# A change to a kernel

A Trainium2 kernel in raw Bass. Each change is traced through the code before it is run; then its result is given, and at the end why.

## The inputs

The reference program's inputs, by name, type and shape:

~~~text
L0_attn_hidden_states: float32 [8, 256, 256]
L0_attn_w_qkv: float32 [256, 768]
L0_attn_b_qkv: float32 [768]
L0_attn_w_proj: float32 [256, 256]
L0_attn_b_proj: float32 [256]
L0_ffn_router_w: float32 [256, 64]
L0_ffn_router_bias: float32 [64]
L0_ffn_wg: float32 [64, 256, 64]
L0_ffn_wu: float32 [64, 256, 64]
L0_ffn_wd: float32 [64, 64, 256]
L0_ffn_swg: float32 [2, 256, 256]
L0_ffn_swu: float32 [2, 256, 256]
L0_ffn_swd: float32 [2, 256, 256]
L1_attn_W_in: float32 [9248, 256]
L1_attn_conv_w: float32 [512, 1, 4]
L1_attn_conv_b: float32 [512]
L1_attn_A_log: float32 [32]
L1_attn_D_param: float32 [512]
L1_attn_dt_bias: float32 [32]
L1_attn_W_out: float32 [256, 512]
L1_ffn_W0: float32 [1024, 256]
L1_ffn_bias0: float32 [1024]
L1_ffn_W1: float32 [256, 1024]
L1_ffn_bias1: float32 [256]
~~~

## The kernel

This version passes the check below. Parts that the changes do not touch are left out, as marked.

~~~python
from contextlib import ExitStack
import concourse.bass as bass
from concourse import mybir
F32 = mybir.dt.float32
F32R = mybir.dt.float32r
BF16 = mybir.dt.bfloat16
F16 = mybir.dt.float16
ALU = mybir.AluOpType
ACT = mybir.ActivationFunctionType
AX = mybir.AxisListType
P = 128
D = 256
KD = D // P
B, S = 8, 256
NT = B * S // P
TOK = B * S
EPS = 1e-5
NH, HD = 16, 16
FE, TOPK = 64, 4
BIG = 3.0e38
SH, SHD, SN = 32, 16, 128
# ... lines 22 to 24 left out
NCH = TOK // CHUNK
TPC = CHUNK // P
# ... lines 27 to 30 left out
class Chip:
    def __init__(self, nc):
        self.nc, self.count = nc, 0
        self.bank, self.held, self.kept = 0, [[], []], 0
    def next_stage(self):
        self.bank = 1 - self.bank
# ... lines 37 to 51 left out
    def memory(self, ctx):
        def sb(name, shape, dt=F32):
            self.count += 1
            return ctx.enter_context(self.nc.sbuf_tensor(f"{name}_{self.count}", shape, dt))
        def pb(name, shape):
            self.count += 1
            return ctx.enter_context(self.nc.psum_tensor(f"{name}_{self.count}", shape, F32))
        return sb, pb
# ... lines 60 to 81 left out
VW = 2 * HD
FRONT = NT // NCH
FSEQS = FRONT // 2
def stage_front(chip, x, xh, xl, ident, vpad, qk_dram, stack, consts, ins):
    nc = chip.nc
    chip.next_stage()
    NB = 2 * KD
    STEPS = NCH * NB
    PARTBUFS = 3
    with ExitStack() as ctx:
        sb, pb = chip.memory(ctx)
# ... lines 93 to 106 left out
        turned = [pb(f"turned{n}", [P, KD, S]) for n in range(2)]
        pq = [pb(f"pq{n}", [P, CHUNK]) for n in range(3)]
        pv = [pb(f"pv{n}", [P, D]) for n in range(2)]
# ... lines 110 to 121 left out
        def tiles(g):
            return slice(g * FRONT, (g + 1) * FRONT)
# ... lines 124 to 127 left out
        with nc.Block() as block:
            @block.sync
            def _(sp):
# ... lines 131 to 140 left out
                for n in range(STEPS):
# ... lines 142 to 153 left out
                for m in range(STEPS - PARTBUFS, STEPS):
# ... lines 155 to 262 left out
            def _(dve):
# ... lines 264 to 295 left out
                def keep(t):
# ... lines 297 to 302 left out
                    for odd in range(2):
                        at = odd * (VW + HD)
                        last = nc.vector.tensor_tensor(pairs[:, :, at:at + HD], heads(pv[t % 2][:], odd),
# ... lines 306 to 327 left out
HALF = NH // 2
UNITS = 2 * B
# ... lines 330 to 335 left out
S_BANKS, T_BANKS = 3, 2
# ... lines 337 to 343 left out
NE = 64
RAWS = 1 + SHARED
FIRST_HIGH, FIRST_LOW = 2 - HALF, 14
EARLY_NORMS = 2
Y_STATS, Y_MEASURE, X_STATS, X_MEASURE = 5, 8, 10, 12
Y_SCALE, ROWS = 9, 13
def chunk_at(block, first):
    g, at = divmod(block - first, 4)
    return g if at == 0 and 0 <= g < EARLY_NORMS else None
def measure(nc, link, norms, kind, tiles):
    moments = norms["moments"]
    for i in tiles:
        last = nc.vector.bn_aggr(moments[:, kind, i, :], norms["stats"][:, kind, i, :])
    link(last)
    part = slice(tiles.start, tiles.stop)
    nc.vector.tensor_scalar(norms["negmean"][:, kind, part], moments[:, kind, part, 0], -1.0, None, ALU.mult)
    return nc.vector.tensor_scalar(norms["var"][:, kind, part], moments[:, kind, part, 1], EPS, None, ALU.add)
def spread(nc, link, norms, kind, tiles):
    part = slice(tiles.start, tiles.stop)
    rstd = norms["rstd"][:, kind, part]
    link(nc.gpsimd.tensor_tensor(rstd, norms["var"][:, kind, part], norms["power"][:], ALU.pow))
    return nc.gpsimd.tensor_tensor(norms["shift"][:, kind, part], norms["negmean"][:, kind, part], rstd, ALU.mult)
# ... lines 366 to 368 left out
def load_stack(sp, qk_dram, stack, in_loaded, u):
    seq, k = u // 2, u % 2
    for side in range(2):
        for run in RUNS:
            r, z, at = run[side]
            src = qk_dram[side, k, seq, at:at + z - r, :, :]
            sp.dma_start(stack[r * HD:z * HD, u % ROOM, side, :, :].rearrange("p j l -> p (j l)"),
                         src.rearrange("r (c j) l -> (r c) (j l)", c=HD)).then_inc(in_loaded[u % ROOM], 16)
def stage_attention(chip, x, vpad, qk_dram, stack, consts, router, y, rows, norms, ident, blank, fill, xs_clear, ins):
    nc = chip.nc
    chip.next_stage()
    STEPS = UNITS * HALF
    LOADS = 2 * len(RUNS)
    with ExitStack() as ctx:
        sb, pb = chip.memory(ctx)
# ... lines 384 to 393 left out
        ps = [pb(f"ps{n}", [P, 512]) for n in range(S_BANKS)]
        pst = [pb(f"pst{n}", [P, 512]) for n in range(T_BANKS)]
        po = [pb(f"po{n}", [P, 2, S]) for n in range(2)]
        misc = pb("misc", [P, 512])
# ... lines 398 to 410 left out
        def tiles(g):
            return range(g * TPC, (g + 1) * TPC)
# ... lines 413 to 420 left out
        with nc.Block() as block:
            @block.sync
            def _(sp):
# ... lines 424 to 427 left out
                def place(u):
                    sp.wait_ge(max_split, u + 1)
                    for part in range(PARTS):
                        row = stack[SHIFT + part:SHIFT + part + 1, u % ROOM, 0, :, :]
                        sp.dma_start(row.rearrange("p j (t l) -> p (j t) l", l=P),
                                     short[:, part, :]).then_inc(shift_loaded[u % 2], 16)
# ... lines 434 to 440 left out
                for name in ("bias", "sums", "places"):
# ... lines 442 to 453 left out
            def _(pool):
# ... lines 455 to 473 left out
                for u in range(UNITS + 2):
# ... lines 475 to 481 left out
                    if g is not None:
                        part = slice(g * TPC, (g + 1) * TPC)
                        pool.wait_ge(y_scaled, g + 1)
                        nc.gpsimd.tensor_tensor(flat(x[:, part, :]), flat(x[:, part, :]), flat(y[:, part, :]),
# ... lines 486 to 491 left out
            def _(pe):
                pe.wait_ge(loaded, 6 * 16)
                pe.wait_ge(ones_set, 2)
                def scores(n):
# ... lines 496 to 501 left out
                    dst = ps[n % S_BANKS]
                    nc.tensor.matmul(dst[:, 0:P], q[:, 0:P], k[:, 0:P], start=True, stop=True)
                    nc.tensor.matmul(dst[:, P:3 * P], q[:, P:S], k, start=True, stop=True,
                                     skip_group_check=True).then_inc(scored, 1)
                def scores_turned(n):
# ... lines 507 to 513 left out
                    nc.tensor.matmul(dst[:, 0:S], k[:, 0:P], q, start=True, stop=False, skip_group_check=True)
                    nc.tensor.matmul(dst[:, 0:P], identb[:], mask[:], start=False, stop=True,
                                     skip_group_check=True)
                    nc.tensor.matmul(dst[:, S:3 * P], k[:, P:S], q[:, P:S], start=True, stop=False,
                                     skip_group_check=True)
                    nc.tensor.matmul(dst[:, S:3 * P], identb[:], mask[:], start=False, stop=True,
                                     skip_group_check=True).then_inc(turned, 1)
                def values(u):
# ... lines 522 to 525 left out
                    for odd in range(2):
                        for m, (lo, col) in enumerate(((0, 0), (P, S))):
                            for side in range(2):
                                for g in range(QUADS):
                                    h = k * HALF + 2 * g + odd
                                    left_side = (vpad[:, 2 * seq + m, h * VW:(h + 1) * VW], ones[:, odd, :])[side]
                                    last = nc.tensor.matmul(
# ... lines 533 to 535 left out
                                        skip_group_check=True)
# ... lines 537 to 545 left out
                def project(seq):
# ... lines 547 to 550 left out
                    for t in range(2):
                        for k in range(KD):
                            last = nc.tensor.matmul(misc[:, t * D:(t + 1) * D], oT[:, seq % 2, k, t * P:(t + 1) * P],
                                                    wproj[:, k, :], start=(k == 0), stop=(k == KD - 1),
                                                    skip_group_check=True)
                    last.then_inc(projected, 1)
                for i in range(-LEAD * HALF, LAST_ADD):
                    n = i + LEAD * HALF
                    if n < STEPS:
                        scores(n)
                    if 0 <= i < STEPS:
# ... lines 562 to 571 left out
            def _(act):
# ... lines 573 to 587 left out
                for i in range(-LEAD * HALF, STEPS + 2 * HALF):
                    n = i + LEAD * HALF
                    if 0 <= i < STEPS:
# ... lines 591 to 607 left out
            def _(dve):
                def maxima(n):
# ... lines 610 to 614 left out
                    src, dst = ps[n % S_BANKS], masked[:, n % 2, :]
# ... lines 616 to 632 left out
                def add(seq):
                    dve.wait_ge(projected, seq + 1)
                    nc.vector.tensor_tensor(y[:, 2 * seq:2 * seq + 2, :], misc[:].rearrange("p (t n) -> p t n", n=D),
                                            bproj[:].unsqueeze(1).broadcast_to([P, 2, D]), ALU.add
# ... lines 637 to 642 left out
                def block_norms(at):
                    seq = (at - Y_STATS) // 2
                    if (at - Y_STATS) % 2 == 0 and 0 <= seq < 2 * EARLY_NORMS:
# ... lines 646 to 649 left out
                    g = chunk_at(at, Y_MEASURE)
                    if g is not None:
                        measure(nc, link, norms, OF_Y, tiles(g)).then_inc(y_measured, 1)
                    g = chunk_at(at, X_STATS)
                    if g is not None:
                        dve.wait_ge(x_added, g + 1)
                        for m in tiles(g):
                            last = nc.vector.bn_stats(norms["stats"][:, OF_X, m, :], x[:, m, :])
                        link(last)
                    g = chunk_at(at, X_MEASURE)
                    if g is not None:
                        measure(nc, link, norms, OF_X, tiles(g)).then_inc(x_measured, 1)
                dve.wait_ge(loaded, 6 * 16)
                for i in range(-LEAD * HALF, LAST_ADD + 1):
                    n = i + LEAD * HALF
                    if n < STEPS:
                        maxima(n)
                    u = i // HALF - 2
                    if i % HALF == AT_BLOCK and 0 <= u < UNITS:
                        for half in range(2):
                            invert(u, half)
                        normalise(u)
                        block_norms(u + 2)
                    if i % HALF == AT_BLOCK + 1 and FIRST_LOW <= i // HALF < FIRST_LOW + RAWS:
                        low(i // HALF - FIRST_LOW)
# ... lines 675 to 684 stand in the diff
SLOT_TILES = NE + OVER
SLOT_ROWS = SLOT_TILES * P
BLANK = 8
BLANKS = SLOT_TILES // BLANK
QUAD = 4
SWIRL = 1
NQ = SLOT_TILES // QUAD
COPIES = 3 * QUAD
DEEP = 3
AHEAD = 4
IN_FLIGHT = 2
WEXP = D + P
U32 = mybir.dt.uint32
I32 = mybir.dt.int32
def stage_moe(chip, begun, router, spare, x, rows, norms, xh, xl, y, ident, xs, ys, t, ins):
    with ExitStack() as same:
        ahead = {"weights": chip.memory(same)[0]("weights", [P, NE, WEXP])}
    ahead["xg"] = rows[:, 0:DEEP * QUAD, :].rearrange("p (n s) d -> p n s d", s=QUAD)
    ahead["rest"] = flat(rows[:, DEEP * QUAD:, :])
    ahead["x_loaded"] = [chip.kept_sem("x_loaded") for _ in range(DEEP)]
    ahead["w_loaded"] = [chip.kept_sem("w_ahead") for _ in range(AHEAD)]
    with ExitStack() as room:
        chip.memory(room)[0]("held", [P, AHEAD * QUAD, WEXP])
        stage_route(chip, x, rows, norms, xh, xl, y, ident, xs, t, ahead, router, ins)
    begun.close()
    with ExitStack() as room:
        chip.memory(room)[0]("taken", [P, NE, WEXP])
        stage_slots(chip, spare, ident, xs, ys, ahead, t, ins)
def quad_rows(dram, g):
    return dram[g * QUAD * P:(g + 1) * QUAD * P, :].rearrange("(p s) d -> p s d", s=QUAD)
def load_quad(sp, xs, ahead, g):
    sp.dma_start(ahead["xg"][:, g % DEEP, :, :], quad_rows(xs, g)).then_inc(ahead["x_loaded"][g % DEEP], 16)
def load_experts(sp, ahead, ins, q, done):
    sp.dma_start(ahead["weights"][:, q * QUAD:(q + 1) * QUAD, :], ins["expert_quads"][q, :, :, :]).then_inc(done, 16)
# ... lines 719 to 725 stand in the diff
    with ExitStack() as ctx:
        sb, pb = chip.memory(ctx)
        logit = sb("logit", [P, NT, NE])
        ranked = sb("ranked", [P, NT, NE + TOPK])
        best = sb("best", [P, NT, 8])
        left = sb("left", [P, NT, NE + TOPK])
        chosen = sb("chosen", [P, NT, NE], BF16)
        expd = sb("expd", [P, NT, NE])
        moved = sb("moved", [P, NT, NE])
        place = sb("place", [P, NT, NE])
        last4 = sb("last4", [P, NT, 8])
        top = sb("top", [P, NT])
        total = sb("total", [P, NT])
        inv = sb("inv", [P, NT])
        count_i = sb("count_i", [P, NE], I32)
        tiles_i = sb("tiles_i", [P, NE], I32)
        scan = sb("scan", [P, 2, 2 * NE])
        table = sb("table", [P, PARTIES + 1, 4, NE])
        row = sb("row", [P, 6, NE])
        until = sb("until", [P, PARTIES, NE])
        before = sb("before", [P, PARTIES, NE])
        own = sb("own", [P, 2])
        own_i = sb("own_i", [P, 2], I32)
        spot = sb("spot", [P, 3, NT, TOPK], U32)
        gate = sb("gate", [P, 2, CHUNK])
# ... lines 751 to 757 stand in the diff
        acc = [pb(f"acc{n}", [P, 2, D]) for n in range(2)]
        turned = [acc[0][:], acc[1][:], pg[0][:].rearrange("p (k l) -> p k l", l=S)]
        logits = [bank[:, 0:TPC * NE].rearrange("p (i e) -> p i e", e=NE) for bank in (pu, pg[1])]
        chain, pool_link = chip.sem("router_chain"), chip.sem("pool_link")
        var_ready, rstd_ready, y_scaled = chip.sem("var_ready"), chip.sem("rstd_ready"), chip.sem("y_scaled")
        xn_ready, xn_turned = chip.sem("xn_ready"), chip.sem("xn_turned")
        hi_ready, lo_ready, logits_out = chip.sem("hi_ready"), chip.sem("lo_ready"), chip.sem("logits_out")
        logits_done = chip.sem("logits_done")
        shifted, exp_done = chip.sem("shifted"), chip.sem("exp_done")
        chosen_done, ranks_done = chip.sem("chosen_done"), chip.sem("ranks_done")
        owner_found, owner_turned, owner_out = (chip.sem(n) for n in ("owner_found", "owner_turned", "owner_out"))
        slots_ready, scattered = chip.sem("slots_ready"), [chip.kept_sem("scattered") for _ in range(IN_FLIGHT)]
        gate_done, up_done, silu_done = chip.sem("gate_done"), chip.sem("up_done"), chip.sem("silu_done")
        prod_done, hi_done, lo_done = chip.sem("prod_done"), chip.sem("hi_done"), chip.sem("lo_done")
        down_done, y_out = chip.sem("down_done"), chip.sem("y_out")
        def tiles(g):
            return slice(g * TPC, (g + 1) * TPC)
        def normed(kind, g):
            return NORM_ORDER.index((kind, g)) + 1
        with nc.Block() as block:
# ... lines 778 to 786 left out
            def _(pool):
# ... lines 788 to 792 left out
                for g in range(EARLY_NORMS, NCH):
                    deviations(OF_Y, g)
                for g in range(NCH):
                    pool.wait_ge(slots_ready, g + 1)
                    for i in range(g * TPC, (g + 1) * TPC):
                        for k in range(TOPK):
                            n = i * TOPK + k
                            if n == BEFORE_ROWS:
                                for late in range(EARLY_NORMS, NCH):
# ... lines 802 to 808 left out
            def _(pe):
                def turn(g):
                    for b in (2 * g, 2 * g + 1):
                        if g >= EARLY_NORMS:
                            pe.wait_ge(xn_ready, b - 2 * EARLY_NORMS + 1)
                        if b >= len(turned):
                            pe.wait_ge(lo_ready, b - len(turned) + 1)
                        for n in range(2):
                            for k in range(KD):
                                last = nc.tensor.transpose(turned[b % len(turned)][:, k, n * P:(n + 1) * P],
                                                           rows[:, 2 * b + n, k * P:(k + 1) * P], ident[:])
                        last.then_inc(xn_turned, 1)
                parts = [(a, w, k) for k in range(KD) for a, w in ((xh, wh), (xh, wl), (xl, wh))]
                def score(g):
                    if g >= 2:
                        pe.wait_ge(logits_out, g - 1)
                    for i in range(TPC):
                        if i % 2 == 0:
                            pe.wait_ge(lo_ready, 2 * g + i // 2 + 1)
                        t0 = (g * TPC + i) * P
                        for m, (a, w, k) in enumerate(parts):
                            last = nc.tensor.matmul(logits[g % 2][:, i, :], a[:, k, t0:t0 + P], w[:, k, :],
# ... lines 831 to 853 stand in the diff
                    rank(g)
# ... lines 855 to 862 stand in the diff
                turn(3)
                score(3)
                place_chunk(2)
                place_chunk(3)
                pe.wait_ge(logits_out, NCH)
                def hidden(bank, s, col, c, done):
                    tok = bass.ts(c, CHUNK)
                    terms = [(w, a, k) for k in range(KD) for w, a in ((sh, xh), (sh, xl), (sl, xh))]
                    for m, (w, a, k) in enumerate(terms):
                        last = nc.tensor.matmul(bank[:], w[:, s, col + k * P:col + (k + 1) * P], a[:, k, tok],
                                                start=(m == 0), stop=(m == len(terms) - 1))
                    last.then_inc(done, 1)
                def down(c, s):
                    pe.wait_ge(lo_done, c * SHARED + (s + 1))
                    if s == 0:
                        after(pe, y_out, c)
                    for i in range(TPC):
                        for m, (a, w) in enumerate(((hh, sh), (hh, sl), (hl, sh))):
                            last = nc.tensor.matmul(acc[i // 2][:, i % 2, :], a[:, s % 2, i * P:(i + 1) * P],
                                                    w[:, s, 2 * D:3 * D], start=(s == 0 and m == 0 and i % 2 == 0),
                                                    stop=(s == SHARED - 1 and m == 2), skip_group_check=True)
# ... lines 884 to 898 left out
                nc.tensor.matmul(pn[0:1, 2 * P:3 * P], own[:, 0:1], ident[:], start=True, stop=True,
                                 skip_group_check=True).then_inc(owner_turned, 1)
                down(NOW - 1, SHARED - 1)
            @block.scalar
            def _(act):
# ... lines 904 to 920 left out
                    for b in (2 * g, 2 * g + 1):
                        high_part(b)
                high_parts(0)
                high_parts(1)
                scale_y(2)
                scale_y(3)
                fill_rows(2)
                high_parts(2)
                fill_rows(3)
                high_parts(3)
                def take(c):
                    act.wait_ge(down_done, (c + 1) * SHARED)
                    for n in range(2):
                        last = nc.scalar.activation(y[:, c * TPC + 2 * n:c * TPC + 2 * n + 2, :], acc[n][:], ACT.Copy)
                    last.then_inc(y_out, 1)
                for n in range(STEPS):
                    act.wait_ge(gate_done, n + 1)
                    if n >= 2:
                        act.wait_ge(prod_done, n - 1)
                    nc.scalar.activation(gate[:, n % 2, :], pg[n % 2][:], ACT.Silu).then_inc(silu_done, 1)
                    act.wait_ge(prod_done, n + 1)
# ... lines 942 to 948 stand in the diff
                        take(n // SHARED - 1)
                take(NOW - 1)
            @block.vector
            def _(dve):
                link = linker(dve, chain)
                def statistics(src, kind, g):
                    for i in range(g * TPC, (g + 1) * TPC):
                        last = nc.vector.bn_stats(norms["stats"][:, kind, i, :], src[:, i, :])
                    link(last)
                    measure(nc, link, norms, kind, range(g * TPC, (g + 1) * TPC)).then_inc(var_ready, 1)
                def add(g):
                    dve.wait_ge(y_scaled, g - EARLY_NORMS + 1)
                    link(nc.vector.tensor_tensor(flat(x[:, tiles(g), :]), flat(x[:, tiles(g), :]),
                                                 flat(y[:, tiles(g), :]), ALU.add))
                def low_parts(g):
                    for b in range(2 * g, 2 * g + 2):
                        dve.wait_ge(hi_ready, b + 1)
                        nc.vector.tensor_tensor(xl[:, :, b * S:(b + 1) * S], turned[b % len(turned)],
                                                xh[:, :, b * S:(b + 1) * S].bitcast(F32),
                                                ALU.subtract).then_inc(lo_ready, 1)
                def choose(g):
                    dve.wait_ge(logits_done, g + 1)
                    link(nc.vector.tensor_tensor(ranked[:, tiles(g), 0:NE], logits[g % 2],
                                                 bias[:].unsqueeze(1).broadcast_to([P, TPC, NE]), ALU.add))
                    nc.vector.tensor_copy(logit[:, tiles(g), :], logits[g % 2]).then_inc(logits_out, 1)
                    for i in range(g * TPC, (g + 1) * TPC):
                        last = nc.vector.max(best[:, i, :], ranked[:, i, :])
                    link(last)
                    for i in range(g * TPC, (g + 1) * TPC):
                        last = nc.vector.match_replace(left[:, i, :], best[:, i, :], ranked[:, i, :], -BIG)
                    link(last)
                    nc.vector.tensor_tensor(chosen[:, tiles(g), :], ranked[:, tiles(g), 0:NE], left[:, tiles(g), 0:NE],
                                            ALU.not_equal).then_inc(chosen_done, 1)
                def set_tables():
                    nc.vector.memset(table[:, 0, N_SEEN:N_LIMIT, :], 0.0)
                    nc.vector.memset(table[:, 0, N_LIMIT, :], float(P))
                    link(nc.vector.tensor_copy(table[:, 0, N_BASE, :], places[:, 0:NE]))
# ... lines 986 to 992 stand in the diff
                    nc.vector.tensor_tensor(here, old[:, N_BASE, :], old[:, N_SEEN, :], ALU.add)
                    link(nc.vector.tensor_scalar(count_i[:], new[:, N_SEEN, :], P - 1.0, None, ALU.add))
                    link(nc.vector.tensor_scalar(tiles_i[:], count_i[:], 7, None, ALU.logical_shift_right))
                    link(nc.vector.tensor_scalar(new[:, N_OVER, :], tiles_i[:], -1.0, 0.0, ALU.add, ALU.max))
                    nc.vector.tensor_scalar(new[:, N_LIMIT, :], new[:, N_OVER, :], float(P), float(P), ALU.mult, ALU.add)
                    nc.vector.tensor_tensor(more, new[:, N_OVER, :], old[:, N_OVER, :], ALU.subtract)
                    link(nc.vector.tensor_tensor(scan[:, 0, NE:], new[:, N_OVER, :], old[:, N_OVER, :], ALU.subtract))
                    for m in range(6):
                        a, b = scan[:, m % 2, :], scan[:, (m + 1) % 2, :]
                        link(nc.vector.tensor_tensor(b[:, NE:], a[:, NE:], a[:, NE - 2 ** m:2 * NE - 2 ** m], ALU.add))
                    start = 0.0 if n == 0 else until[:, n - 1, NE - 1:NE]
                    link(nc.vector.tensor_scalar(until[:, n, :], scan[:, 0, NE:], start, None, ALU.add))
                    link(nc.vector.tensor_tensor(ahead, until[:, n, :], new[:, N_OVER, :], ALU.subtract))
                    link(nc.vector.tensor_scalar(ahead, ahead, float(P), float((NE - 1) * P), ALU.mult, ALU.add))
                    link(nc.vector.tensor_tensor(gap, ahead, old[:, N_BASE, :], ALU.subtract))
                    if n + 1 < PARTIES:
# ... lines 1009 to 1017 stand in the diff
                    link(nc.vector.tensor_tensor(moved[:, part, :], ranks, every(limit), ALU.is_ge))
                    link(nc.vector.tensor_tensor(moved[:, part, :], moved[:, part, :], every(gap), ALU.mult))
                    link(nc.vector.scalar_tensor_tensor(moved[:, part, :], ranks, 1.0, moved[:, part, :],
                                                        ALU.add, ALU.add))
                    link(nc.vector.tensor_tensor(moved[:, part, :], moved[:, part, :], every(here), ALU.add))
                    link(nc.vector.tensor_tensor(place[:, part, :], moved[:, part, :], chosen[:, part, :], ALU.mult))
                    for i in range(g * TPC, (g + 1) * TPC):
                        last = nc.vector.max(last4[:, i, :], place[:, i, :])
                    link(last)
                    spots = [spot[:, n, part, :] for n in range(3)]
                    link(nc.vector.tensor_scalar(slots[:, part, :], last4[:, part, 0:TOPK], -1.0, None, ALU.add))
                    link(nc.vector.tensor_scalar(spots[1], slots[:, part, :], 7, SWIRL, ALU.logical_shift_right,
                                                 ALU.logical_shift_left))
                    link(nc.vector.tensor_tensor(spots[0], slots[:, part, :], spots[1], ALU.add))
                    link(nc.vector.tensor_scalar(spots[0], spots[0], P - 1, 2, ALU.bitwise_and,
                                                 ALU.logical_shift_left))
                    nc.vector.tensor_scalar(spots[1], slots[:, part, :], 7, QUAD - 1, ALU.logical_shift_right,
                                            ALU.bitwise_and)
                    link(nc.vector.tensor_scalar(spots[2], slots[:, part, :], 9, 9, ALU.logical_shift_right,
                                                 ALU.logical_shift_left))
                    link(nc.vector.tensor_tensor(spots[0], spots[0], spots[1], ALU.bitwise_or))
                    nc.vector.tensor_tensor(slots[:, part, :], spots[0], spots[2], ALU.bitwise_or
# ... lines 1040 to 1043 left out
                    link(nc.vector.tensor_scalar(own_i[:, 0:1], own[:, 1:2], 0.0, None, ALU.add))
                    link(nc.vector.tensor_scalar(own_i[:, 1:2], own_i[:, 0:1], NE - 1, None, ALU.bitwise_and))
                    nc.vector.tensor_copy(own[:, 0:1], own_i[:, 1:2]).then_inc(owner_found, 1)
                def step(n):
                    dve.wait_ge(silu_done, n + 1)
                    dve.wait_ge(up_done, n + 1)
                    if n >= 2:
                        dve.wait_ge(lo_done, n - 1)
                        dve.wait_ge(hi_done, n - 1)
                    nc.vector.tensor_tensor(prod[:, n % 2, :], gate[:, n % 2, :], pu[:], ALU.mult).then_inc(prod_done, 1)
                    dve.wait_ge(hi_done, n + 1)
                    if n >= 2:
                        dve.wait_ge(down_done, n - 1)
                    nc.vector.tensor_tensor(hl[:, n % 2, :], prod[:, n % 2, :], hh[:, n % 2, :].bitcast(F32),
                                            ALU.subtract).then_inc(lo_done, 1)
                statistics(y, OF_Y, 2)
                nc.vector.memset(ranked[:, :, NE:], BIG)
                link(nc.vector.memset(scan[:], 0.0))
                set_tables()
                low_parts(0)
                low_parts(1)
# ... lines 1065 to 1099 stand in the diff
                        link(nc.vector.tensor_tensor(moved[:], moved[:], expd[:], ALU.mult))
                        link(nc.vector.tensor_reduce(share[:, :, k], moved[:], AX.X, ALU.add))
                dve.wait_ge(owner_turned, 1)
                nc.vector.tensor_copy(owner[:], pn[0:1, 2 * P:3 * P]).then_inc(owner_out, 1)
def stage_slots(chip, spare, ident, xs, ys, ahead, t, ins):
    nc = chip.nc
    chip.next_stage()
    owner = t["owner"]
    with ExitStack() as ctx:
        sb, pb = chip.memory(ctx)
        xg, weights = ahead["xg"], ahead["weights"]
        xT = sb("xT", [P, 2, QUAD, D])
        gate = sb("gate", [P, 2, QUAD * P])
        hT = ahead["rest"].rearrange("p (n c) -> p n c", n=2)
        copies = sb("copies", [P, COPIES, WEXP])
        yg = [spare[:, n, 0:QUAD * D].rearrange("p (s d) -> p s d", d=D) for n in range(2)]
        pt = [pb(f"pt{n}", [P, 2, D]) for n in range(2)]
        pgu = [pb(f"pgu{n}", [P, QUAD * P]) for n in range(2)]
        py = [[pb(f"py{n}{k}", [P, QUAD, P]) for k in range(KD)] for n in range(2)]
        w_loaded = ahead["w_loaded"] + [chip.sem("w_loaded") for _ in range(AHEAD, NE // QUAD)]
        x_loaded = ahead["x_loaded"]
# ... lines 1121 to 1261 left out
def stage_mid(chip, x, y, xh, xl, ys, moe, t, ident, ins):
# ... lines 1263 to 1267 left out
    with ExitStack() as ctx:
        sb, pb = chip.memory(ctx)
# ... lines 1270 to 1290 left out
        turned = [pb(f"turned{n}", [P, KD, S]) for n in range(2)]
        pin = [pb(f"pin{n}", [P, CHUNK]) for n in range(3)]
        pv = [pb(f"pv{n}", [P, CHUNK]) for n in range(2)]
        pt = pb("pt", [P, NT, SH])
# ... lines 1295 to 1321 left out
        def tiles(g):
            return slice(g * TPC, (g + 1) * TPC)
# ... lines 1324 to 1329 left out
        with nc.Block() as block:
# ... lines 1331 to 1393 left out
            def _(pe):
# ... lines 1395 to 1440 left out
                def late_down(n):
# ... lines 1442 to 1445 left out
                    for i in range(TPC):
                        for m, (a, w) in enumerate(((hh, sh), (hh, sl), (hl, sh))):
                            last = nc.tensor.matmul(acc[i // 2][:, i % 2, :], a[:, i * P:(i + 1) * P],
                                                    w[:, s, 2 * D:3 * D], start=(s == 0 and m == 0 and i % 2 == 0),
                                                    stop=(s == SHARED - 1 and m == 2), skip_group_check=True)
# ... lines 1451 to 1605 left out
            def _(dve):
# ... lines 1607 to 1701 left out
                nc.vector.scalar_tensor_tensor(ld_tok[:], soft[:], -1.0,
                                               rate[:].unsqueeze(1).broadcast_to([P, NT, SH]), ALU.mult, ALU.mult
# ... lines 1704 to 1710 left out
def stage_ssm(chip, x, xh, xl, y, ys, moe, ident, ins):
    with ExitStack() as outer:
# ... lines 1713 to 1729 left out
        with ExitStack() as joint:
            sb, pb = chip.memory(joint)
# ... lines 1732 to 1734 left out
            shared = {
# ... lines 1736 to 1738 left out
                "banks": [pb(f"joint{n}", [P, CHUNK]) for n in range(JOINT)],
# ... lines 1740 to 1747 left out
PER = 2 * GROUPS
# ... lines 1749 to 1751 left out
BPC = CHUNK // S
# ... lines 1753 to 1764 left out
def stage_ssm_heads(chip, x, xh, xl, y, t, shared, ins):
# ... lines 1766 to 1772 left out
    with ExitStack() as ctx:
        sb, pb = chip.memory(ctx)
# ... lines 1775 to 1793 left out
        pcb = [pb(f"pcb{n}", [P, CHUNK]) for n in range(2)]
        py = [pb(f"py{n}", [P, CHUNK]) for n in range(2)]
        pstate = pb("pstate", [P, B * SHD])
# ... lines 1797 to 1814 left out
        def sums(head):
# ... lines 1816 to 1821 left out
        with nc.Block() as block:
            @block.sync
            def _(sp):
# ... lines 1825 to 1842 left out
                for n in range(HEAD_STEPS):
# ... lines 1844 to 1848 left out
                    sp.dma_start(cumrow[:, n % CUMS, :], row.broadcast_to([P, CHUNK])
# ... lines 1850 to 1863 left out
                for half in range(2):
                    part = slice(half * PER // 2, (half + 1) * PER // 2)
                    sp.dma_start(shared["ffn_raw"][:, part, :], ins["ffn_w"][:, part, :]
                                 ).then_inc(shared["raw_loaded"][half], 16)
            @block.gpsimd
            def _(pool):
# ... lines 1870 to 1875 left out
                def split(b, j):
# ... lines 1877 to 1880 left out
                    nc.gpsimd.tensor_tensor(wh[:, j, :], wraw[:, i % 2, :], none[:].broadcast_to([P, WCOL]),
# ... lines 1882 to 1885 left out
                def values(b, j):
                    h = ORDER[j]
                    at = h % 2 * SHD
                    nc.gpsimd.tensor_copy(padded[:, j, :, at:at + SHD], val[:, b, :, h * SHD:(h + 1) * SHD]
# ... lines 1890 to 1911 left out
            def _(pe):
# ... lines 1913 to 1919 left out
                def states(i):
# ... lines 1921 to 1927 left out
                    for k in range(KD):
                        last = nc.tensor.matmul(pstate[:], wraw[:, i % 2, k * P:(k + 1) * P],
                                                sums(b * PER + ORDER[j])[:, k * P:(k + 1) * P],
# ... lines 1931 to 1950 left out
                def outputs(n):
# ... lines 1952 to 1960 left out
                    for i in range(TPC):
                        for g in range(GROUPS):
                            last = nc.tensor.matmul(
# ... lines 1964 to 1966 left out
                                start=(not odd and i == 0), stop=(odd == 1), skip_group_check=True)
                    for q in range(BPC):
                        at = (c * BPC + q) * 2 * SHD
                        for g in range(GROUPS):
                            head = b * PER + ORDER[odd * GROUPS + g]
                            last = nc.tensor.matmul(
                                bank[g * 32:(g + 1) * 32, q * S + P:(q + 1) * S],
                                sums(head)[:, at:at + 2 * SHD], cS[:, (n - GROUPS + 1 + g) % KEEP, q, :],
                                start=False, stop=(odd == 1), skip_group_check=True)
# ... lines 1976 to 2005 left out
            def _(act):
# ... lines 2007 to 2022 left out
                for q in range(B):
                    n = q * KD
                    act.wait_ge(summed, n + 1)
                    at = slice(q * SHD, (q + 1) * SHD)
                    src = psum[n % len(psum)][:].rearrange("p (h d) -> p h d", d=SHD)
                    nc.scalar.activation(early[:, :, at], src[:, 0:EARLY, :], ACT.Copy)
                    nc.scalar.activation(late[:, :, at], src[:, EARLY:SH, :], ACT.Copy).then_inc(sums_out[0], 1)
# ... lines 2030 to 2036 left out
            def _(dve):
                def decayed_values(q):
# ... lines 2039 to 2043 left out
                    nc.vector.tensor_tensor(dst, src, by.unsqueeze(3).broadcast_to([P, NC, PER, SHD]),
                                            ALU.mult).then_inc(decayed, 1)
                def keep_sums(q):
                    n = q * KD + 1
                    dve.wait_ge(summed, n + 1)
                    at = slice(P + q * SHD, P + (q + 1) * SHD)
                    src = psum[n % len(psum)][:].rearrange("p (h d) -> p h d", d=SHD)
                    nc.vector.tensor_copy(early[:, :, at], src[:, 0:EARLY, :])
                    nc.vector.tensor_copy(late[:, :, at], src[:, EARLY:SH, :]).then_inc(sums_out[1], 1)
                def keep_states(i):
# ... lines 2054 to 2056 left out
                    nc.vector.tensor_tensor(
                        sums(head).rearrange("p (q z d) -> p q z d", z=2, d=SHD),
                        pstate[:].rearrange("p (q d) -> p q d", d=SHD).unsqueeze(2).broadcast_to([P, B, 2, SHD]),
                        pick[:, head % 2, :].rearrange("p (z d) -> p z d", d=SHD).unsqueeze(1)
                        .broadcast_to([P, B, 2, SHD]), ALU.mult).then_inc(state_out, 1)
                def mask_row(n):
# ... lines 2063 to 2065 left out
                    nc.vector.tensor_tensor(masked[:, n % 2, :].rearrange("p (i l) -> p i l", l=P),
                                            cumrow[:, n % CUMS, :].rearrange("p (i l) -> p i l", l=P),
                                            mask[:].unsqueeze(1).broadcast_to([P, TPC, P]), ALU.add
# ... lines 2069 to 2122 left out
def stage_back(chip, t, x, y, xh, ident, shared, ins):
# ... lines 2124 to 2129 left out
    with ExitStack() as ctx:
        sb, pb = chip.memory(ctx)
# ... lines 2132 to 2146 left out
        turned = [pb(f"turned{n}", [P, KD, S]) for n in range(2)]
        ph = [pb(f"ph{n}", [P, CHUNK]) for n in range(2)]
        banks = shared["banks"]
        acc = [banks[JOINT - 1][:].rearrange("p (i d) -> p i d", d=D), pb("acc1", [P, 2, D])[:]]
# ... lines 2151 to 2167 left out
        def tiles(g):
            return slice(g * TPC, (g + 1) * TPC)
        def bank_of(b):
            return banks[b] if b < JOINT else banks[(b - JOINT) % (JOINT - 1)]
        with nc.Block() as block:
# ... lines 2173 to 2191 left out
            def _(pe):
# ... lines 2193 to 2219 left out
                def down(g, n):
# ... lines 2221 to 2226 left out
                    for i in range(TPC):
                        for j, w in enumerate((wh, wl)):
                            last = nc.tensor.matmul(acc[i // 2][:, i % 2, :], hid[:, m % DEEP_HID, i * P:(i + 1) * P],
                                                    w[:, n, D:2 * D], start=(n == 0 and j == 0 and i % 2 == 0),
                                                    stop=(n == NFH - 1 and j == 1), skip_group_check=True)
# ... lines 2232 to 2305 left out
            def _(dve):
# ... lines 2307 to 2335 left out
                def leave(g):
                    dve.wait_ge(down_done, (g + 1) * NFH)
                    for i in range(TPC // 2):
                        last = nc.vector.tensor_tensor(y16[:, 2 * i:2 * i + 2, :], acc[i][:],
                                                       bias1[:].unsqueeze(1).broadcast_to([P, 2, D]), ALU.add)
# ... lines 2341 to 2368 left out
def program(nc, io):
    with ExitStack() as mem:
# ... lines 2371 to 2383 left out
        def fill(sp, blank, part):
            rows = xs.rearrange("(a p n) d -> a p (n d)", p=P, n=BLANK)
            sp.dma_start(rows[part, :, :], flat(blank[:])).then_inc(xs_clear, 16)
        with ExitStack() as att:
# ... lines 2388 to 2410 left out
            router = {name: begun.enter_context(nc.sbuf_tensor("router_" + name, shape, dt, side="right"))
                      for name, shape, dt in (("sl", [P, SHARED, WBLK], F32R), ("wl", [P, KD, NE], F32R),
                                              ("sh", [P, SHARED, WBLK], F32R), ("wh", [P, KD, NE], F32R),
                                              ("bias", [P, NE], F32), ("sums", [P, 2, P], BF16),
# ... lines 2415 to 2439 left out
def layouts(a):
    import numpy as np
    def bcast(v):
        return np.broadcast_to(v.reshape(1, -1), (P, v.size)).copy()
# ... lines 2444 to 2456 left out
    for part in range(PARTS):
        alibi[part, 0] = left.astype(alibi.dtype)[:, None]
        left = left - left.astype(alibi.dtype).astype(np.float32)
        alibi[part, 1] = np.arange(S)
# ... lines 2461 to 2479 left out
    sums = np.ones((P, 2, P), np.float32)
    sums[:, 0] = ~low & ~np.eye(P, dtype=bool)
    out["router_sums"] = sums.astype(np.dtype("bfloat16"))
# ... lines 2483 to 2523 left out
~~~

## The check

Each version is built for the chip and then run in the instruction-level simulator with its race detector on. The run must end, and the outputs must be finite and agree with the reference within bounds. A version can fail by a data race, a semaphore race, a deadlock, NaN or inf, wrong values, a read of memory that it has not written, or a refusal by the build. The simulator fills memory that was never written with NaN and refuses most reads of bytes that still belong to an earlier tile.

## Change 1, to the kernel above

~~~diff
--- before.py
+++ after.py
@@ -675,10 +675,10 @@
                     if i % HALF == AT_ADD and u >= 2 and u % 2 == 0:
                         add(u // 2 - 1)
 OVER = NE
-PARTIES = 2
+PARTIES = NCH
 N_SEEN, N_OVER, N_LIMIT, N_BASE = range(4)
 NORM_ORDER = [(OF_Y, 2), (OF_Y, 3), (OF_X, 2), (OF_X, 3)]
-BEFORE_ROWS = 6
+BEFORE_ROWS = 5
 LATE = 2
 NOW = NCH - LATE
 LATE_STEPS = SHARED * LATE
@@ -719,7 +719,7 @@
 def stage_route(chip, x, rows, norms, xh, xl, y, ident, xs, t, ahead, router, ins):
     nc = chip.nc
     chip.next_stage()
-    TB = 8
+    TB = TPC
     STEPS = SHARED * NOW
     slots, share, owner = t["slots"], t["share"], t["owner"]
     wh, wl, bias, sums, places, sh, sl = (router[n] for n in ("wh", "wl", "bias", "sums", "places", "sh", "sl"))
@@ -751,7 +751,8 @@
         prod = sb("prod", [P, 2, CHUNK])
         hh = sb("hh", [P, 2, CHUNK], F32R)
         hl = sb("hl", [P, 2, CHUNK], F32R)
-        ps = [pb(f"ranks{n}", [P, TB, NE]) for n in range(2)]
+        ranks = [pb(f"ranks{n}", [P, 2 * TB, NE]) for n in range(2)]
+        ps = [ranks[n % 2][:, n // 2 * TB:(n // 2 + 1) * TB, :] for n in range(NCH)]
         pn = pb("counts", [P, CHUNK])
         pg = [pb(f"pg{n}", [P, CHUNK]) for n in range(2)]
         pu = pb("pu", [P, CHUNK])
@@ -831,23 +832,18 @@
                                                     start=(m == 0), stop=(m == len(parts) - 1))
                     last.then_inc(logits_done, 1)
                 def count(g):
-                    n = g * TPC // TB
                     for j in range(g * TPC, (g + 1) * TPC):
-                        nc.tensor.matmul(pn[:, n * NE:(n + 1) * NE], sums[:, 1, :], chosen[:, j, :],
-                                         start=(j == n * TB), stop=(j == (n + 1) * TB - 1), skip_group_check=True)
+                        nc.tensor.matmul(pn[:, g * NE:(g + 1) * NE], sums[:, 1, :], chosen[:, j, :],
+                                         start=(j == g * TB), stop=(j == (g + 1) * TB - 1), skip_group_check=True)
                 def rank(g):
-                    n = g * TPC // TB
-                    at = g * TPC % TB
-                    last = nc.tensor.matmul(ps[n][:, at:at + TPC, :], sums[:, 0, :], chosen[:, tiles(g), :],
-                                            start=(at == 0), stop=False, skip_group_check=True)
-                    for j in range(g * TPC, (g + 1) * TPC):
-                        to = j + 1 - n * TB
-                        if to < TB:
-                            last = nc.tensor.matmul(ps[n][:, to:, :], sums[:, 1, :],
-                                                    chosen[:, j:j + 1, :].broadcast_to([P, TB - to, NE]),
-                                                    start=False, stop=(to == TB - 1), skip_group_check=True)
-                    if at:
-                        last.then_inc(ranks_done, 1)
+                    nc.tensor.matmul(ps[g], sums[:, 0, :], chosen[:, tiles(g), :], start=True, stop=False,
+                                     skip_group_check=True)
+                    for to in range(1, TB):
+                        j = g * TB + to - 1
+                        last = nc.tensor.matmul(ps[g][:, to:, :], sums[:, 1, :],
+                                                chosen[:, j:j + 1, :].broadcast_to([P, TB - to, NE]),
+                                                start=False, stop=(to == TB - 1), skip_group_check=True)
+                    last.then_inc(ranks_done, 1)
                 def place_chunk(g):
                     pe.wait_ge(chosen_done, g + 1)
                     count(g)
@@ -855,8 +851,8 @@
                 turn(0)
                 turn(1)
                 score(0)
+                place_chunk(0)
                 score(1)
-                place_chunk(0)
                 place_chunk(1)
                 turn(2)
                 score(2)
@@ -942,7 +938,7 @@
                     if n >= 2:
                         act.wait_ge(down_done, n - 1)
                     nc.scalar.activation(hh[:, n % 2, :], prod[:, n % 2, :], ACT.Copy).then_inc(hi_done, 1)
-                    if n == 1:
+                    if n == 2:
                         act.wait_ge(shifted, 1)
                         nc.scalar.activation(flat(expd[:]), flat(logit[:]), ACT.Exp).then_inc(exp_done, 1)
                     if n % SHARED == 0 and n:
@@ -986,7 +982,7 @@
                 def tables(n):
                     old, new = table[:, n, :, :], table[:, n + 1, :, :]
                     limit, here, more, ahead, gap, step_by = (row[:, m, :] for m in range(6))
-                    dve.wait_ge(ranks_done, n + 1)
+                    dve.wait_ge(ranks_done, n + 1 if n < EARLY_NORMS else NCH)
                     link(nc.vector.tensor_tensor(new[:, N_SEEN, :], old[:, N_SEEN, :], pn[:, n * NE:(n + 1) * NE],
                                                  ALU.add))
                     nc.vector.tensor_tensor(limit, old[:, N_LIMIT, :], old[:, N_SEEN, :], ALU.subtract)
@@ -1009,9 +1005,7 @@
                         link(nc.vector.scalar_tensor_tensor(step_by, more, 0.0, gap, ALU.is_gt, ALU.mult))
                         link(nc.vector.tensor_tensor(new[:, N_BASE, :], old[:, N_BASE, :], step_by, ALU.add))
                 def find_slots(g):
-                    n = g * TPC // TB
-                    at = g * TPC % TB
-                    ranks, part = ps[n][:, at:at + TPC, :], tiles(g)
+                    ranks, part = ps[g], tiles(g)
                     def every(row):
                         return row.unsqueeze(1).broadcast_to([P, TPC, NE])
                     limit, here, gap = row[:, 0, :], row[:, 1, :], row[:, 4, :]
@@ -1065,35 +1059,38 @@
                 statistics(y, OF_Y, 3)
                 choose(0)
                 add(2)
-                choose(1)
                 tables(0)
                 find_slots(0)
                 statistics(x, OF_X, 2)
                 add(3)
                 statistics(x, OF_X, 3)
+                choose(1)
+                tables(1)
                 find_slots(1)
                 low_parts(2)
                 choose(2)
                 low_parts(3)
                 choose(3)
-                tables(1)
+                tables(2)
                 find_slots(2)
                 step(0)
+                tables(3)
+                step(1)
                 find_slots(3)
-                step(1)
+                step(2)
                 find_owners()
                 link(nc.vector.tensor_reduce(top[:], logit[:], AX.X, ALU.max))
                 nc.vector.tensor_tensor(logit[:], logit[:], top[:].unsqueeze(2).broadcast_to([P, NT, NE]),
                                         ALU.subtract).then_inc(shifted, 1)
-                step(2)
+                step(3)
                 dve.wait_ge(exp_done, 1)
                 link(nc.vector.tensor_tensor(flat(expd[:]), flat(expd[:]), flat(chosen[:]), ALU.mult))
                 link(nc.vector.tensor_reduce(total[:], expd[:], AX.X, ALU.add))
                 link(nc.vector.reciprocal(inv[:], total[:]))
                 link(nc.vector.tensor_tensor(expd[:], expd[:], inv[:].unsqueeze(2).broadcast_to([P, NT, NE]), ALU.mult))
-                for n in range(3, STEPS):
+                for n in range(4, STEPS):
                     step(n)
-                    k = n - 3
+                    k = n - 4
                     if k < TOPK:
                         link(nc.vector.tensor_tensor(moved[:], place[:],
                                                      last4[:, :, k:k + 1].broadcast_to([P, NT, NE]), ALU.is_equal))
~~~

### Trace

1. The hunks in order.
 - `PARTIES` goes from 2 to `NCH`. It sizes `table`, `until` and `before`.
 - `BEFORE_ROWS` goes from 6 to 5: the Pool loop's point for the late norms.
 - `TB` goes from 8 to `TPC`.
 - PSUM: two tensors `ranks{n}` of `[P, 2 * TB, NE]`. `ps` becomes four half-bank views.
 - `count(g)` and `rank(g)`: one group per chunk in `pn` and `ps[g]`, and `ranks_done` rises once per chunk.
 - PE order: `place_chunk(0)` moves before `score(1)`.
 - ScalarE: the exp moves from n == 1 to n == 2.
 - `tables(n)`: the wait is n + 1 for n < 2, else `NCH`.
 - `find_slots(g)`: reads `ps[g]`.
 - VectorE order: `choose(1)` later, four `tables` calls, steps shifted by one, tail loop from 4 with `k = n - 4`.

2. Sizes. `tiles(g)` spans TPC tiles. Reading columns `2 * P:3 * P` of `pn` and `b * S` with two blocks per chunk gives CHUNK = 512, so NCH = 4, TPC = 4 and TB = 4. `ranks{n}` is 8 * 64 fp32 = 2048 bytes, one bank. Banks: ranks 2, pn 1, pg 2, pu 1, acc 2, total 8 of 8, as before. The views are ps[0] = bank ranks0 tiles 0:4, ps[1] = ranks1 0:4, ps[2] = ranks0 4:8, ps[3] = ranks1 4:8. Each matmul output is at most 256 columns inside one bank.

3. SBUF. `table` grows from 3 to 5 rows of 1024 bytes (+2048), and `until` and `before` by 512 each: 3072 bytes per partition. Other allocations are left out, so no total can be formed.

4. Do the `start=True` groups harm each other? The Trainium skill's PSUM page says a first matmul clears the written bits of the whole bank on the quadrants it writes, not its data, and that an open group in that bank and those quadrants would then lose its sum. `rank(2)` clears ranks0 when group 0 has finished, and PE writes land in issue order. Group 0's data stays, and no later matmul adds to it. In `pn`, `count(g)` issues its four matmuls contiguously, then `rank(g)` goes to another bank. No two groups in one bank are open together.

5. Values of `rank(g)`. For g = 1: the first matmul writes exclusive in-tile ranks for tiles 4..7. to = 1 takes j = 4 into local tiles 1:4; to = 2, j = 5 into 2:4; to = 3, j = 6 into 3:4. Each tile gets all earlier tiles of its chunk. For g = 3, j runs 12, 13, 14. The free shapes match (TB - to by 64).

6. Bank collisions on `pn` and ranks, PE against VectorE.
 - `tables(0)` waits `ranks_done` 1 and reads `pn[:, 0:64]`. The next `pn` write is `count(1)`, behind `chosen_done` 2, incremented by `choose(1)`. `choose(1)` stands after `tables(0)` and `find_slots(0)`, whose PSUM reads are closed by `link`.
 - `tables(1)` and `find_slots(1)` wait for 2. `count(2)` waits `chosen_done` 3, from `choose(2)`, which is later.
 - Could `tables(2)` read `pn` during `count(3)`? It waits for `NCH`, so 4, after every count and rank. The same count covers `find_slots(2)` reading ranks0, and chunk 3.
 - `find_slots(0)` reads ranks0; `rank(2)` is the next writer there and sits behind `choose(2)`.
 The unusual wait is what closes this.

7. The owner transpose writes `pn[0:1, 256:384]`; the counts now occupy 0:256. No overlap. `own` is read after `owner_found`, incremented in `find_owners()`, which follows `tables(3)`. PE's own wait lies in the omitted lines.

8. Table arithmetic over four parties. Position in an expert = SEEN + rank; base plus position gives the slot. With a new overflow block, base should be (NE + until - more) * P - old LIMIT. Since old LIMIT = (old OVER + 1) * P, this is (NE - 1 + until - new OVER) * P, exactly `ahead`. With more = 0, `step_by` is 0 and the base stays; no chosen rank reaches `limit`. With more > 0, SEEN has passed the old limit, so all later tokens up to the new LIMIT belong in the new block. This holds for any n. `new` LIMIT and OVER are written for every n, and N_BASE for n = 0, 1, 2, so `tables(3)` reads a written `table[:, 3, N_BASE]`. `table[:, 4]` exists (PARTIES + 1 = 5). Overflow tiles: 8192 assignments are 64 tiles, so the sum of floor((count - 1) / 128) stays under 64 = OVER, whatever the parties.

9. `until[:, n]` starts from `until[:, n - 1, NE - 1]`, written and linked by the previous call. The scan makes six passes ending in `scan[:, 0]`, and the left half stays zero from the memset. `find_owners` is mostly left out; its printed tail masks with `NE - 1`, which yields the expert from a flat party * 64 + expert index for any number of parties.

10. `row` reuse. `tables(1)` overwrites `limit`, `here`, `gap` read by `find_slots(0)`; those reads are linked. `tables(3)` follows `find_slots(2)` and precedes `find_slots(3)`, with only `step` between, which touches none of `row`.

11. Deadlock through PE. `place_chunk(0)` waits `chosen_done` 1 before `score(1)`. `choose(0)` needs `logits_done` 1 only, preceded by `low_parts(0)`, `low_parts(1)` and `statistics(y, OF_Y, 3)`. Closes. `choose(1)` needs `score(1)`, which waits `lo_ready` 3 and 4, already given. `add(2)` and `add(3)` wait for ScalarE's `scale_y`, after `high_parts(1)`, which needs `turn(1)`, issued before `score(0)`. Closes.

12. Late blocks. `turn(2)` waits `xn_ready`, fed after the X norms, which need `var_ready` 3 and 4 and Pool passing n = 5. Pool reaches n = 5 after `slots_ready` 1 from `find_slots(0)`, before the X statistics; n = 5 is still in g = 0 (i = 1, k = 1). `statistics(x, OF_X, 3)` waits for no slot of chunk 1. `low_parts(2)` then needs `turn(2)`, behind `place_chunk(1)`, met by `choose(1)`. `score(3)` wants `logits_out` 2, from `choose(1)`. `place_chunk(3)` needs `choose(3)`, just before `tables(2)`'s wait for 4. All reachable.

13. ScalarE at n == 2: `hi_done` 3 is incremented before the wait on `shifted`. VectorE's `step(2)` needs `silu_done` 3, `hi_done` 3, `down_done` 1, then `shifted` follows. `step(3)` needs `silu_done` 4, after the exp. With the old n == 1, VectorE's `step(2)` before `shifted` would have waited for `silu_done` 3 for ever; the shift matches the new order. `expd` is read after `exp_done`.

14. Does the tail cover all k? k = 0..3 needs STEPS >= 8. The passing code needed STEPS >= 7, and STEPS = SHARED * 2 is even, so it is at least 8. At STEPS = 8, n = 4..7 gives k = 0..3.

15. Names: inside `find_slots`, `ranks` is a local of that function and `ps` comes from the closure. `ps[g][:, to:, :]` slices a view, legal. No other printed user of `ps` in this stage remains.

16. Weighing. No printed line shows a fault. The riskiest access is VectorE reading `pn` and the half-banks while PE places chunks 2 and 3; `dve.wait_ge(ranks_done, n + 1 if n < EARLY_NORMS else NCH)`, with `choose(1)` and `choose(2)` placed late, closes it. What remains open is the 3 KiB of SBUF and the omitted owner lines. The forecast is a pass.

Verdict before the run: it passes the check (chance of passing: 85 in 100).

### Result

The version passed the check. It also gave the right result on a Trainium2 chip.

## Why change 1 passed

A near version failed with a data race:

~~~text
PsumBankConflict: PSUM bank conflict (core 0): PE WRITE(counts_148) and the earlier DVE READ(counts_148) both use PSUM bank 2, partitions 0-31, and nothing orders them: the earlier instruction is DVE instruction #909 and engine PE is only synchronized with DVE instructions through #908.
Prior Instruction I-5117 : DVE TensorTensor wait:S[ranks_done_168]>=3 out=[dt.float32@table_135_set+768:[[1280, 128], [1, 64]]] in=[dt.float32@table_135_set+512:[[1280, 128], [1, 64]], dt.float32@counts_148_set+128:[[512, 128], [1, 64]]] op=AluOpType.add  update:S[router_chain_154]++1
[cut]
~~~

From that version to this one:

~~~diff
--- before.py
+++ after.py
@@ -983,5 +983,5 @@
                     old, new = table[:, n, :, :], table[:, n + 1, :, :]
                     limit, here, more, ahead, gap, step_by = (row[:, m, :] for m in range(6))
-                    dve.wait_ge(ranks_done, n + 1)
+                    dve.wait_ge(ranks_done, n + 1 if n < EARLY_NORMS else NCH)
                     link(nc.vector.tensor_tensor(new[:, N_SEEN, :], old[:, N_SEEN, :], pn[:, n * NE:(n + 1) * NE],
                                                  ALU.add))
~~~

The easiest place to break is `pn`, the `counts` bank that every `count(g)` writes and every `tables(n)` reads.

For the first two chunks the order of issue protects it. `tables(0)` and `tables(1)`, with their linked reads, stand before `choose(1)` and `choose(2)`, and `count(1)` and `count(2)` wait for the `chosen_done` of those.

`tables(2)` is different: it stands after `choose(3)`. `count(3)` waits only for `chosen_done` 4, which `choose(3)` raises. `dve.wait_ge(ranks_done, n + 1 if n < EARLY_NORMS else NCH)` makes `tables(2)` wait for 4, raised by the last matmul of `rank(3)`, so all writes of `count(3)` are over.

The near version waits for `n + 1`, that is 3. Its message names this read: wait `ranks_done_168` >= 3 and counts offset +128, which is 2 * 64. The PE write is `count(3)`. PE is synchronised only through DVE #908, likely the `chosen_done` increment of `choose(3)`; the read is #909.

The columns differ, 128:192 against 192:256. The deciding rule is the PSUM skill page's: two engines in one bank and quadrant collide whatever the address. The message applies the same rule.

The trace in hindsight. Step 6 decided it: it asked whether `tables(2)` could read `pn` during `count(3)` and closed that with the wait for `NCH`; the near message confirms exactly that pair.



Steps 7, 9 and 12 rested partly on left-out lines: PE's wait on `owner_found`, the body of `find_owners`, and the increments of `slots_ready` and `xn_ready`. Step 3 left the SBUF total open. The pass settles that the 3072 added bytes fit, and that the owner path and the late norms work in the simulator; the chip run also gave the right result.

To carry over. When a PSUM bank shared by several chunks is read per chunk, find for each read every TensorE write to any column of that bank after its own chunk's, and check for each that the write waits for the read or the read waits for the write. A wait for the chunk's own result does not do this once the semaphore that releases the next chunk's write is already raised.
